# A change to a kernel

A Trainium2 kernel in raw Bass. Each change is traced through the code before it is run; then its result is given, and at the end why.

## The inputs

From the reference program:

~~~python
kernel_name = 'mk_perceiver_d2_seqx_r8_67aae6'
~~~

The reference program's inputs, by name, type and shape:

~~~text
x: float32 [1, 64, 128]
ctx_1024: float32 [1, 6272, 128]
mask_SxS2_ik0: int32 [64, 6272]
L0_xattn_W_q: float32 [128, 1024]
L0_xattn_W_k: float32 [128, 1024]
L0_xattn_W_v: float32 [128, 1024]
L0_xattn_W_o: float32 [1024, 128]
L0_attn_qkv: float32 [384, 128]
L0_attn_wo: float32 [128, 128]
L0_ffn_router_w: float32 [8, 128]
L0_ffn_gate_w: float32 [8, 512, 128]
L0_ffn_up_w: float32 [8, 512, 128]
L0_ffn_down_w: float32 [8, 128, 512]
L1_xattn_Wq: float32 [128, 1024]
L1_xattn_Wk: float32 [128, 1024]
L1_xattn_Wv: float32 [128, 1024]
L1_xattn_Wo: float32 [1024, 128]
L1_xattn_bo: float32 [128]
L1_attn_Wq: float32 [128, 128]
L1_attn_Wk: float32 [128, 128]
L1_attn_Wv: float32 [128, 128]
L1_attn_Wb: float32 [128, 4]
L1_attn_conv_w_q: float32 [128, 4]
L1_attn_conv_w_k: float32 [128, 4]
L1_attn_conv_w_v: float32 [128, 4]
L1_attn_fir_short_w: float32 [4, 32, 5]
L1_attn_fir_long_w: float32 [4, 32, 64]
L1_attn_mlp_w1: float32 [144, 128]
L1_attn_mlp_b1: float32 [128]
L1_attn_mlp_w2: float32 [128, 4]
L1_attn_mlp_b2: float32 [4]
L1_attn_logit_temp: float32 [1]
L1_attn_conv_res_logit: float32 [4]
L1_attn_rms_w: float32 [32]
L1_attn_Wo: float32 [128, 128]
L1_ffn_W_in: float32 [128, 512]
L1_ffn_b_in: float32 [512]
L1_ffn_W_out: float32 [512, 128]
L1_ffn_b_out: float32 [128]
~~~

## The kernel

This version passes the check below. Parts that the changes do not touch are left out, as marked.

~~~python
from contextlib import ExitStack
from functools import partial
import numpy as np
import concourse.bass as bass
from concourse import mybir
P = 128
S = 64
D = 128
H = 16
DK = 64
PAIRS = H // 2
NK = 6272
KT = NK // P
# ... lines 14 to 19 stand in the diff
FF = 512
FT = FF // P
PIECE = EXPERTS * FF // 2
AH, AD = 16, 8
DH, DD = 4, 32
FIR_S, FIR_L, TAPS = 5, 64, 4
LEVELS = 6
BRANCHES = [3, 0, 2, 1]
VALUE_BANKS = ((2, 1), (2, 1), (6, 4))
QK_BANKS = ((0, 1), (4, 5))
GATE_BANKS, DOWN_BANKS = (2, 3, 4, 5), (6, 7, 0, 1)
WARM = [0, 2, 6, 6, 6, 6]
FIR_AT = (18, 22, 27, 32, 37, 42, 47, 50)
FLOOR = 0.08
MASKED = -1e20
MASK_SLOTS = 6
# ... lines 36 to 42 left out
STEPS = CH * RT
BUFS, HALF_BUFS = 4, 5
PV_LAG, ADD_LAG = 5, 6
POOL_FROM = 4
TURN_BANKS, PV_BANKS = (4, 5), (6, 7)
# ... lines 48 to 53 left out
F16 = mybir.dt.float16
# ... lines 55 to 59 left out
for _name, _width in [("ident", P), ("ones", P), ("block32", P), ("later", S), ("upto", S), ("head8", AH),
# ... lines 61 to 72 left out
def constants():
# ... lines 74 to 79 left out
    put("ident", np.eye(P))
# ... lines 81 to 97 left out
def level_masks():
    t = np.zeros((P, LEVELS, S), np.float32)
    u, at = np.arange(P)[:, None] % S, np.arange(S)[None]
    for level in range(LEVELS):
        t[:, level, :] = ((u >> level) + 1 == (at >> level)) * ((at >> level) % 2 == 1)
    return t
def build(nc, dram):
    with ExitStack() as ctx:
        def sb(name, shape, dt=F32):
            return ctx.enter_context(nc.sbuf_tensor(name, shape, dt))
        sems = {}
        def sem(name):
            if name not in sems:
                sems[name] = ctx.enter_context(nc.semaphore(name))
            return sems[name]
        ps = ctx.enter_context(nc.psum_tensor("ps", [P, 8, 512], F32))
# ... lines 114 to 123 stand in the diff
        bound = sb("bound", [P, 2, 5])
        g_scale = sb("g_scale", [P, 2])
        descale = sb("descale", [P, 2])
        ch_scale = sb("ch_scale", [P, 1])
        ch_back = sb("ch_back", [P, 1])
        u_back = sb("u_back", [P, 1])
        shifted = sb("shifted", [P, CH * RT])
        wq = sb("wq", [P, H * DK])
        wkT = sb("wkT", [P, PAIRS, D])
        w_qT = wq[:].rearrange("p (j d) -> p j d", j=PAIRS)
        w_qk = (w_qT, wkT)
        wv = sb("wv", [P, H * DK])
        wo = sb("wo", [P, PAIRS, D])
        a_w = sb("a_w", [P, 4 * D])
        moe = sb("moe", [P, 3 * EXPERTS * FF])
        gateT, upT = moe[:, 0:EXPERTS * FF], moe[:, EXPERTS * FF:2 * EXPERTS * FF]
# ... lines 140 to 149 left out
        ident = C("ident")
        regions = [[moe, EXPERTS * FF, 3 * EXPERTS * FF], [ctxN, 0, KT * D]]
        def late(rows, *shape):
            n = int(np.prod(shape))
            region = next(g for g in regions if g[2] - g[1] >= n)
            v = region[0][0:rows, region[1]:region[1] + n]
            region[1] += n
            return v.rearrange("p (a b) -> p a b", a=shape[0]) if len(shape) > 1 else v
        stats6 = sb("stats6", [P, 6])
        mv = sb("mv", [P, 2])
        veps = sb("veps", [P, 1])
        rstd = sb("rstd", [P, 1])
        xn = sb("xn", [P, D])
        xnT = sb("xnT", [P, P])
        GT_parts = sb("GT_parts", [P, 2, RT * P], F16)
        probs = sb("probs", [P, 4, CK])
        scrap = probs[:, 2:4, :].rearrange("p b k -> p (b k)")
        probsT = sb("probsT", [P, BUFS, CK])
        halves = sb("halves", [P, HALF_BUFS, 2, CK], F16)
# ... lines 169 to 185 stand in the diff
        aqT = probsT[:, 1, 2 * D:3 * D]
        kexp = UT[:].rearrange("p r (a t) -> p (r a) t", a=2)
        sm = probs[:, 0, 0:8 * S].rearrange("p (h t) -> p h t", h=8)
        sm2 = probs[:, 1, 0:8 * S].rearrange("p (h t) -> p h t", h=8)
        smx = sb("smx", [P, 8])
        ssum = sb("ssum", [P, 8])
        PT = probsT[:, 0, 0:4 * P].rearrange("p (j c) -> p j c", j=4)
        rot1 = PT[:, 0:2, :].rearrange("p a b -> p (a b)")
        rot2 = PT[:, 2:4, :].rearrange("p a b -> p (a b)")
        o_s = sb("o_s", [S, D])
        oT = sb("oT", [P, 2, S])
        nlog = sb("nlog", [P, 1])
        eprob = sb("eprob", [P, EXPERTS])
        top8 = sb("top8", [P, 8])
        topi = sb("topi", [P, 8], U32)
# ... lines 201 to 277 left out
        def on_pe(L, n):
            return L == 0 and n % 4 == 3 or n >= STEPS - 3 or n == STEPS - 5
        def on_vector(L, n):
            if L == 0:
                return n in (0, 2) or 4 <= n < 30 and n % 4 == 1 or n == STEPS - 4
            return n % 4 == 3 or n in (0, 1, STEPS - 4)
        def steps_to(L, n):
            return [(l, m) for l in range(L + 1) for m in range(STEPS if l < L else n)]
# ... lines 286 to 291 left out
        def turn_banks(n):
            return {STEPS - 2: (0, 1), STEPS - 1: (2, 3)}.get(n, TURN_BANKS)
# ... lines 294 to 296 left out
            return halves[:, dma_index(L, n) % HALF_BUFS, :, :]
        def turned(L, n, ago=0):
            k = dma_index(L, n) - ago
            return sem(f"turned{k % HALF_BUFS}"), 16 * (k // HALF_BUFS + 1)
        @block.sync
        def _(sp):
            def load(name, dst, src):
                sp.dma_start(dst, dram[src]).then_inc(sem("ld_" + name), 16)
            load("x", x[:], "x")
            load("cst", cst[:], "cst")
            def load_mask(c):
                sp.dma_start(mask_raw(c), dram["mask"][:, c * CK:(c + 1) * CK]).then_inc(sem(f"ld_mask{c}"), 16)
            def load_experts(i):
                part = slice(i * PIECE, (i + 1) * PIECE)
                for name, at in (("gateT", 0), ("upT", 1), ("downT", 2)):
# ... lines 312 to 321 stand in the diff
                sp.wait_ge(*lower_of(L, n))
                if n >= BUFS:
                    sp.wait_ge(sem("pv_done"), L * STEPS + n - BUFS + 1)
                sp.dma_start_transpose(probsT_parts[:, n % BUFS, :, :].rearrange("p h (k r) -> p (h k) r", r=P),
                                       halves_of(L, n).rearrange("p h k -> p (h k)")).then_inc(turned(L, n)[0], 16)
            for c in range(CH):
                keys = slice(c * CK, (c + 1) * CK)
                sp.dma_start(ctxT_raw[:, keys], dram["ctxT"][:, keys]).then_inc(sem(f"ld_ctxT{c}"), 16)
            for c in range(4):
                load_mask(c)
            turn_ctx(0)
            for c in range(4, CH):
                load_mask(c)
            load("par", par[:], "par")
            for n in range(STEPS):
                turn(0, n)
                if n % RT == 3 and n // RT + 1 < CH:
# ... lines 339 to 342 left out
            sp.wait_ge(sem("ctxT_ready"), CH)
            sp.wait_ge(sem("mask_ready"), CH)
            load_experts(0)
            load_experts(1)
            sp.wait_ge(sem("y_ready"), 1)
            load("out1", wv[:], "wv1")
            load("out1", wo[:], "wo1")
            for n in range(STEPS):
# ... lines 351 to 355 left out
            sp.wait_ge(sem("result"), 1)
            sp.dma_start(dram["out"], out_s).then_inc(sem("stored"), 16)
            sp.wait_ge(sem("stored"), 16)
        def flash_pe(pe, L):
            base = L * STEPS
            def score(n):
                c, r, b = n // RT, n % RT, n % 2
                if n >= 2:
                    pe.wait_ge(sem("negmax_ready"), base + n - 1)
# ... lines 365 to 368 left out
                for h, (at, width) in enumerate(((0, 4 * P), (4 * P, CK - 4 * P))):
                    for g_part, c_part in ((0, 0), (0, 1), (1, 0)):
                        keys = 2 * c * CK + c_part * CK + at
                        ins = pe.matmul(ps[:, 2 * b + h, 0:width], GT_parts[:, g_part, r * P:(r + 1) * P],
                                        ctxT_parts[:, keys:keys + width], start=(g_part == 0 and c_part == 0),
                                        stop=(g_part == 1))
                ins.then_inc(sem("scores_ready"), 1)
            def turn(n):
                k = pe_index(L, n)
                pe.wait_ge(sem("exp_done"), base + n + 1)
                if k > 0 and n < STEPS - 2:
                    pe.wait_ge(sem("p_lower"), 2 * k)
                for t in range(TC):
                    ins = pe.transpose(ps[:, turn_banks(n)[t // 4], t % 4 * P:(t % 4 + 1) * P],
                                       probs[:, n % BUFS, t * P:(t + 1) * P], ident)
                    if t == 3:
                        ins.then_inc(sem("p_turned_lo"), 1)
                ins.then_inc(sem("p_turned_hi"), 1)
# ... lines 387 to 393 stand in the diff
                    pe.wait_ge(sem("p_upper"), 2 * pe_index(L, n) + 2)
# ... lines 395 to 405 stand in the diff
            score(1)
            for i in range(STEPS + PV_LAG):
                if i + 2 < STEPS:
                    score(i + 2)
                if 1 <= i < STEPS - 2 and on_pe(L, i - 1):
                    turn(i - 1)
                if i == STEPS + PV_LAG - 1:
                    turn_u_pe(pe, L, range(0, 4))
                if i >= PV_LAG:
                    pv(i - PV_LAG)
                else:
                    stay_warm(pe, 7, 2)
                if i == STEPS - 1:
                    turn(i - 2)
                if STEPS - 1 <= i <= STEPS:
                    turn(i - 1)
        def flash_act(act, L):
            base = L * STEPS
            def exps(n):
                if n >= RT:
                    act.wait_ge(sem("negmax_ready"), base + n + 1)
                    act.activation(alpha[:, n:n + 1], negmax[:, n:n + 1], ACT.Exp,
# ... lines 428 to 434 stand in the diff
                    act.wait_ge(*turned(L, n, HALF_BUFS))
                act.copy(halves_of(L, n)[:, 0, :], probs[:, n % BUFS, :]).then_inc(sem("upper_done"), 1)
            def turned_upper(n):
                k = pe_index(L, n)
                act.wait_ge(sem("p_turned_lo"), k + 1)
                if n >= BUFS:
                    act.wait_ge(sem("pv_done"), base + n - BUFS + 1)
                act.copy(probsT_parts[:, n % BUFS, 0, 0:4 * P], ps[:, turn_banks(n)[0], :]).then_inc(sem("p_upper"), 1)
                act.wait_ge(sem("p_turned_hi"), k + 1)
                act.copy(probsT_parts[:, n % BUFS, 0, 4 * P:CK],
                         ps[:, turn_banks(n)[1], 0:CK - 4 * P]).then_inc(sem("p_upper"), 1)
            for i in range(STEPS + 2):
                if i < STEPS:
                    exps(i)
                if i == 0:
                    upper(0)
                if 2 <= i <= STEPS and not on_pe(L, i - 1):
# ... lines 452 to 458 left out
        def flash_dve(dve, L, aside={}):
            base = L * STEPS
            def maximum(n):
                b = n % 2
                dve.wait_ge(sem("scores_ready"), base + n + 1)
# ... lines 464 to 467 left out
                        dve.wait_ge(sem("p_turned_hi"), pe_index(L, n - BUFS) + 1)
                    else:
                        dve.wait_ge(*lower_of(L, n - BUFS))
                if n >= RT:
                    dve.wait_ge(sem("negmax_ready"), base + n - RT + 1)
                if L == 0:
                    added = maskb[:, n // RT * CK:(n // RT + 1) * CK]
                else:
                    added = zero[:].broadcast_to([P, CK])
                scored = ps[:, 2 * b:2 * b + 2, :].rearrange("p h k -> p (h k)")[:, 0:CK]
                dve.tensor_tensor_reduce(out=probs[:, n % BUFS, :], in0=scored, in1=added,
                                         scale=descale[:, L:L + 1], scalar=negmax[:, n:n + 1], op0=ALU.add,
                                         op1=ALU.min, accum_out=negmax[:, n + RT:n + RT + 1]).then_inc(
                    sem("negmax_ready"), 1)
                dve.wait_ge(sem("negmax_ready"), base + n + 1)
# ... lines 483 to 503 stand in the diff
                    dve.tensor_tensor(probsT_parts[:, n % BUFS, 1, a:a + w], ps[:, turn_banks(n)[part], 0:w],
                                      probsT_parts[:, n % BUFS, 0, a:a + w], ALU.subtract).then_inc(sem("p_lower"), 1)
            for i in range(STEPS + ADD_LAG):
                if i < STEPS:
                    maximum(i)
                if i in aside:
                    aside[i]()
                if 2 <= i < STEPS + 2 and on_vector(L, i - 2) and not on_pe(L, i - 2):
                    lower(dve, L, i - 2)
                if 3 <= i < STEPS + 3 and on_pe(L, i - 3):
                    turned_lower(i - 3)
                if i >= ADD_LAG:
                    add(i - ADD_LAG)
                    if i - ADD_LAG >= (CH - 1) * RT:
                        invert((i - ADD_LAG) % RT)
        def channel_max_dve(dve, chunks):
            for c in chunks:
                dve.wait_ge(sem(f"ld_ctxT{c}"), 16)
                dve.tensor_reduce(ch_amax[:, c:c + 1], ctxT_raw[:, c * CK:(c + 1) * CK], AX, ALU.max,
                                  apply_absolute_value=True).then_inc(sem("ch_max"), 1)
        def channel_scales_dve(dve, seq):
            whole = ch_amax[:, CH + 1:CH + 2]
            dve.wait_ge(sem("ch_max"), CH)
            dve.wait_ge(sem("zeroed"), 1)
            seq(dve.tensor_reduce(whole, ch_amax[:, 0:CH + 1], AX, ALU.max))
# ... lines 529 to 532 left out
            seq(dve.reciprocal(ch_scale[:], whole))
# ... lines 534 to 537 left out
        def ctxT_first_dve(dve, half):
# ... lines 539 to 541 left out
            dve.scalar_tensor_tensor(ctxT_parts[:, CK + half * HALF:CK + (half + 1) * HALF], ctxT_raw[:, keys],
                                     ch_scale[:], ctxT_parts[:, keys], ALU.mult,
                                     ALU.subtract).then_inc(sem("ctxT_ready" if half else "ctxT_lower"), 1)
        def bound_dve(dve, seq, L, total):
            b = bound[:, L, :]
            seq(dve.tensor_copy(b[:, 0:3], total))
# ... lines 548 to 561 left out
        def descale_dve(dve, seq, L, kappa):
            seq(dve.reciprocal(descale[:, L:L + 1], kappa))
# ... lines 564 to 587 left out
        def stay_warm(pe, bank, k):
            for _ in range(k):
                pe.matmul(ps[:, bank, 0:P], ident, ident, start=True, stop=True)
        def norm_pe(pe, i):
# ... lines 592 to 594 left out
            if i < 4:
                pe.transpose(ps[:, 7, 0:P], xn[:], ident).then_inc(sem("ln_turned"), 1)
            else:
                pe.transpose(ps[:, 7, 0:S], xn[0:S, :], C("ident", slice(0, S))[:, 0:S]).then_inc(sem("ln_turned"), 1)
            if i < 5:
                stay_warm(pe, 2, 2)
        def fold_q_pe(pe, i, src):
            if i == 0:
                for j in range(PAIRS):
# ... lines 604 to 608 left out
                for swap in range(2):
                    for k in range(PAIRS // 2):
                        for par_ in range(2):
                            rows, half = slice(par_ * DK, (par_ + 1) * DK), par_ ^ swap
                            j, col = 4 * half + k, k * P + par_ * S
                            ins = pe.matmul(ps[:, 4 + half, col:col + S], wkT[rows, j, :], QT[rows, j, :],
                                            start=True, stop=True)
                            if swap == 0 and k == PAIRS // 2 - 1:
# ... lines 617 to 625 left out
            for half in range(2):
                for k in range(PAIRS // 2):
                    for par_ in range(2):
                        for side in range(2):
                            rows, col = slice(side * S, (side + 1) * S), k * P + par_ * S
                            ins = pe.matmul(ps[rows, 4 + half, col:col + S], w_qk[par_][:, 4 * half + k, rows],
                                            src[:, 0:S], start=True, stop=True)
                ins.then_inc(sem("g_ready"), 1)
        def fold_weights_pe(pe):
            for j in range(PAIRS):
# ... lines 636 to 646 left out
        def fold_q_dve(dve, seq, i):
# ... lines 648 to 661 left out
            if i == 2:
                dve.tensor_scalar(GT[:, 0:4, :].rearrange("p r c -> p (r c)"), ps[:, 4, :], DK ** -0.5, None,
                                  ALU.mult).then_inc(sem("g_copied"), 1)
                return
            seq(dve.tensor_scalar(GT_parts[:, 0, 0:4 * P], ps[:, 4, :], g_scale[:, i:i + 1], None, ALU.mult))
# ... lines 667 to 670 left out
        def g_lower_dve(dve, i, half):
# ... lines 672 to 674 left out
            dve.scalar_tensor_tensor(GT_parts[:, 1, cols], ps[:, 4 + half, :], g_scale[:, i:i + 1],
                                     GT_parts[:, 0, cols], ALU.mult, ALU.subtract).then_inc(sem("g_copied"), 1)
        def channel_sum_act(act, c):
            act.wait_ge(sem(f"ld_ctxT{c}"), 16)
            act.activation(probs[:, c // 4, :], ctxT_raw[:, c * CK:(c + 1) * CK], ACT.Abs,
                           accum_out=ch_amax[:, c:c + 1]).then_inc(sem("ch_max"), 1)
        def fold_q_act(act, i):
            if i == 0:
                loaded(act, "in0")
                act.activation(scrap[:, 0:PAIRS * D], wkT[:].rearrange("p j d -> p (j d)"), ACT.Square,
                               accum_out=squares[:, 0:1])
# ... lines 686 to 690 left out
                act.activation(scrap[:, PAIRS * D:PAIRS * D + PAIRS * S], QT.rearrange("p j s -> p (j s)"), ACT.Square,
                               accum_out=squares[:, 1:2]).then_inc(sem("squares"), 1)
                channel_sum_act(act, 4)
                act.wait_ge(sem("ch_scale"), 1)
                act.activation(ctxT_parts[:, 0:CK], ctxT_raw[:, 0:CK], ACT.Copy,
                               scale=ch_scale[:]).then_inc(sem("ctxT_upper"), 1)
            act.wait_ge(sem("g_ready"), 2 * i + 2)
            if i == 2:
                act.activation(GT[:, 4:8, :].rearrange("p r c -> p (r c)"), ps[:, 5, :], ACT.Copy,
                               scale=DK ** -0.5).then_inc(sem("g_upper"), 1)
                return
            act.wait_ge(sem("g_scale"), i + 1)
            act.activation(GT_parts[:, 0, 4 * P:8 * P], ps[:, 5, :], ACT.Copy,
                           scale=g_scale[:, i:i + 1]).then_inc(sem("g_upper"), 1)
        def project_pe(pe, L, i):
            for j in range(PAIRS):
# ... lines 707 to 719 left out
                if j % (PAIRS // 2) == PAIRS // 2 - 1:
# ... lines 721 to 723 left out
            if i == 1:
                pe.wait_ge(sem("o_copied"), i + 1)
                pe.wait_ge(sem("o_copied_act"), i + 1)
                for k in range(PAIRS // 2):
                    for half in range(2):
                        j = half * PAIRS // 2 + k
                        ins = pe.matmul(ps[half * S:(half + 1) * S, 3, 0:D], OT[:, j, 0, :], wo[:, j, :],
                                        start=(k == 0), stop=(k == PAIRS // 2 - 1))
                ins.then_inc(sem("y_ready"), 1)
                return
            for j in range(PAIRS):
                if j == 0:
                    pe.wait_ge(sem("o_copied"), i + 1)
                if j == PAIRS // 2:
                    pe.wait_ge(sem("o_copied_act"), i + 1)
                if i == 0:
                    ins = pe.matmul(ps[:, 3, 0:D], OT[:, j, :, :].rearrange("p a s -> p (a s)"), wo[:, j, :],
                                    start=(j == 0), stop=(j == PAIRS - 1))
                else:
                    ins = pe.matmul(ps[0:S, 3, 0:D], OT[:, j, 0, :], wo[:, j, :], start=(j == 0),
                                    stop=(j == PAIRS - 1))
            ins.then_inc(sem("y_ready"), 1)
        def output_half(i, half):
            js = slice(half * PAIRS // 2, (half + 1) * PAIRS // 2)
            given = ps[:, VALUE_BANKS[i][half], 0:4 * S].rearrange("p (j s) -> p j s", j=4)
            if i:
                return OT[:, js, 0, :], given
            return OT[:, js, :, :], given.unsqueeze(2).broadcast_to([P, PAIRS // 2, 2, S])
        def project_dve(dve, i):
            dve.wait_ge(sem("o_ready"), 2 * i + 1)
            dve.tensor_copy(*output_half(i, 0)).then_inc(sem("o_copied"), 1)
        def project_act(act, i):
            act.wait_ge(sem("o_ready"), 2 * i + 2)
            act.copy(*output_half(i, 1)).then_inc(sem("o_copied_act"), 1)
        def context_half(half, a):
            js = slice(2 * half, 2 * half + 2)
            return (UT[:].rearrange("p (j a) c -> p j a c", a=2)[:, js, a, :],
                    ps[:, 2 * half + a, 0:2 * P].rearrange("p (j c) -> p j c", j=2))
        def turn_u_pe(pe, L, tiles):
            for r in tiles:
# ... lines 764 to 770 stand in the diff
            dve.wait_ge(sem("ch_back"), 1)
            dve.tensor_scalar(UT[:, RT - 1, :], ps[:, 0, 0:P], u_back[:], None,
                              ALU.mult).then_inc(sem("ut_last"), 1)
# ... lines 774 to 781 stand in the diff
                               scale=u_back[:]).then_inc(sem("ut_copied"), 1)
            for r in range(RT - 2):
                scale(r)
            act.wait_ge(sem("ch_back"), 1)
            copy(0, 0, 4)
            scale(RT - 2)
            scale(RT - 1)
# ... lines 789 to 798 stand in the diff
            fold_q_pe(pe, 0, xnT)
            stay_warm(pe, 6, 12)
            pe.wait_ge(sem("g_copied"), 1)
            flash_pe(pe, 0)
            turn_u_pe(pe, 0, range(4, RT - 1))
            loaded(pe, "out0")
            project_pe(pe, 0, 0)
            loaded(pe, "in1")
            fold_weights_pe(pe)
            norm_pe(pe, 1)
            pe.wait_ge(sem("ln_xnT"), 2)
            loaded(pe, "small_attn")
            pe.wait_ge(sem("w_qk_ready"), 2)
            pe.matmul(ps[:, 0, 0:2 * D], xnT[:], a_w[:, 0:2 * D], start=True, stop=True)
            pe.matmul(ps[:, 1, 0:D], xnT[:], a_w[:, 2 * D:3 * D], start=True, stop=True).then_inc(sem("a_given"), 1)
            stay_warm(pe, 6, 6)
            pe.wait_ge(sem("a_made"), A_MADE["rotated"])
            pe.transpose(ps[:, 2, 0:P], qk[:, 0:D], ident)
            pe.transpose(ps[:, 2, P:2 * P], qk[:, D:2 * D], ident).then_inc(sem("a_given"), 1)
# ... lines 818 to 825 left out
            for j in range(4):
                ins = pe.transpose(ps[:, 4, j * P:(j + 1) * P], sm[:, 2 * j:2 * j + 2, :].rearrange("p a t -> p (a t)"),
                                   ident)
# ... lines 829 to 838 left out
            pe.transpose(ps[:, 6, 0:S], o_s[:], C("ident", slice(0, S))[:, 0:S]).then_inc(sem("a_given"), 1)
# ... lines 840 to 846 left out
            def gate_up(e):
                if e >= 4:
                    pe.wait_ge(sem("m_h"), e - 3)
                for i, w in enumerate((gateT, upT)):
                    for f in range(FT):
                        for side in range(2):
                            at = (e * FT + f) * P + side * S
                            col = (i * FT + f) * S
                            ins = pe.matmul(ps[side * S:(side + 1) * S, GATE_BANKS[e % 4], col:col + S],
                                            w[:, at:at + S], xnT[:, 0:S], start=True, stop=True)
# ... lines 857 to 897 left out
            for half in range(2):
                if half:
                    pe.wait_ge(sem("g_upper"), 3)
                for k in range(RT // 2):
                    for side in range(2):
                        rows = slice(side * S, (side + 1) * S)
                        ins = pe.matmul(ps[rows, 3 - half, k * S:(k + 1) * S], GT[:, half * RT // 2 + k, rows], o1T,
# ... lines 905 to 907 left out
            for f in range(FT):
                ins = pe.transpose(ps[:, 5, f * P:(f + 1) * P], wqi[:, f, :], ident)
            ins.then_inc(sem("f_wturned"), 1)
            stay_warm(pe, 6, 8)
            for half in range(2):
                pe.wait_ge(sem("b_probs"), half + 1)
                for k in range(2):
                    j = 2 * half + k
                    ins = pe.transpose(ps[:, 4 + 3 * half, k * P:(k + 1) * P],
                                       sm[:, 2 * j:2 * j + 2, :].rearrange("p a t -> p (a t)"), ident)
# ... lines 918 to 929 left out
            def conv(i, bank, col):
                for k in range(TAPS):
                    for side in range(2):
                        rows = slice(side * S, (side + 1) * S)
                        ins = pe.matmul(ps[rows, bank, col:col + S], conv_w[:, i, k, rows], xpad[:, k:k + S],
# ... lines 935 to 943 left out
            def by_head(bank, left, right):
                for h in range(DH):
                    dims, side = slice(h * DD, (h + 1) * DD), h // 2
                    ins = pe.matmul(ps[side * S:(side + 1) * S, bank + h % 2, 0:S], left[dims, :], right[dims, :],
# ... lines 948 to 956 left out
            def hop_x(level, right, width):
                for a in range(2):
                    for side in range(2):
                        rows = slice(side * S, (side + 1) * S)
                        ins = pe.matmul(ps[rows, 0, a * width:(a + 1) * width], LT[rows, level, a, :],
                                        right[rows, a, 0:width], start=True, stop=True)
# ... lines 963 to 974 left out
            for side in range(2):
                rows = slice(side * S, (side + 1) * S)
                pe.matmul(ps[rows, 6, 0:S], vpad[rows, FIR_L - 1:], ident[rows, rows], start=True, stop=True)
            for k in range(FIR_S):
                for side in range(2):
                    rows = slice(side * S, (side + 1) * S)
                    at = FIR_L - FIR_S + k
                    ins = pe.matmul(ps[rows, 6, S:2 * S], vpad[rows, at:at + S], fir_short[rows, k, :], start=(k == 0),
# ... lines 983 to 985 left out
            for side in range(2):
                rows = slice(side * S, (side + 1) * S)
                ins = pe.matmul(ps[rows, 5, 0:S], R[rows, :], ident[rows, rows], start=True, stop=True)
# ... lines 989 to 1020 left out
            for a in range(2):
                ins = pe.transpose(ps[0:16, 3, a * P:(a + 1) * P], st[:, a, :, :].rearrange("p b k -> p (b k)"), ident)
# ... lines 1023 to 1037 left out
            for side in range(2):
                rows = slice(side * S, (side + 1) * S)
                ins = pe.matmul(ps[rows, 6, 0:S], om[rows, :], ident[rows, rows], start=True, stop=True)
# ... lines 1041 to 1046 left out
            for i, rows in enumerate((tokens, slice(0, P))):
                n = rows.stop
                pe.wait_ge(sem("f_amx"), i + 1)
                pe.matmul(ps[:, 1 + i, 0:n], amx[rows, :].broadcast_to([n, P]), C("ident", rows)[:, 0:n], start=True,
                          stop=True).then_inc(sem("f_amxb"), 1)
                if i == 0:
                    for side in range(2):
                        half = slice(side * S, (side + 1) * S)
                        pe.matmul(ps[half, 0, 0:S], x[tokens, half], C("ident", tokens)[:, 0:S], start=True, stop=False)
# ... lines 1056 to 1058 left out
                    pe.wait_ge(sem("f_xq"), 1)
                    for f in range(FT):
                        for side in range(2):
                            half = slice(side * S, (side + 1) * S)
                            ins = pe.matmul(ps[half, 3 + f, 0:S], winq[:, f, half], xq, start=True, stop=True)
                        ins.then_inc(sem("f_hidden"), 1)
            pe.wait_ge(sem("f_hq"), 1)
            for f in range(FT):
                for side in range(2):
                    half = slice(side * S, (side + 1) * S)
                    ins = pe.matmul(ps[half, 0, 0:S], wqo[:, f, half], hid[:, f, :], start=False, stop=(f == FT - 1))
            ins.then_inc(sem("f_y"), 1)
        @block.gpsimd
        def _(pool):
            steps = [0]
            def pseq(ins):
# ... lines 1075 to 1083 stand in the diff
            pool.memset(xpad[:, 0:TAPS - 1], 0.0).then_inc(sem("pads"), 1)
            pool.memset(vpad[:, 0:FIR_L - 1], 0.0).then_inc(sem("pads"), 1)
            loaded(pool, "cst")
            norm_pool(pool, 0)
            def mask(c):
                pool.wait_ge(sem(f"ld_mask{c}"), 16)
                pool.tensor_scalar(maskb[:, c * CK:(c + 1) * CK], mask_raw(c), 0.0, MASKED, ALU.is_equal,
                                   ALU.mult).then_inc(sem("mask_ready"), 1)
            def ctxT_upper(c):
                raw = ctxT_raw[:, c * CK:(c + 1) * CK]
                pseq(pool.tensor_tensor(raw, raw, ch_scale[:].broadcast_to([P, CK]), ALU.mult))
                pseq(pool.tensor_copy(ctxT_parts[:, 2 * c * CK:(2 * c + 1) * CK], raw))
            def ctxT_lower(c):
                pool.tensor_tensor(ctxT_parts[:, (2 * c + 1) * CK:(2 * c + 2) * CK], ctxT_raw[:, c * CK:(c + 1) * CK],
                                   ctxT_parts[:, 2 * c * CK:(2 * c + 1) * CK], ALU.subtract).then_inc(
                    sem("ctxT_ready"), 1)
# ... lines 1100 to 1104 left out
            for n in range(STEPS):
# ... lines 1106 to 1109 left out
                c, part = 2 + (n - POOL_FROM) // 6, (n - POOL_FROM) % 6
                if n >= POOL_FROM and c < CH:
                    if part == 0:
                        ctxT_upper(c)
                    if part == 2:
                        ctxT_lower(c)
                    if part == 4:
                        mask(c)
            def quantise_weights(k, stage):
                w, q = ((win, wqi), (wout, wqo))[k]
                up, back = (wsc[:, m, k * FT:(k + 1) * FT].unsqueeze(2).broadcast_to([P, FT, D]) for m in range(2))
                if stage == 0:
                    pool.wait_ge(sem("f_scales"), 1)
                    pseq(pool.tensor_tensor(q, w[:], up, ALU.mult))
                elif stage == 1:
                    pseq(pool.tensor_scalar(q, q, ROUND, ROUND, ALU.add, ALU.subtract))
                elif stage == 2:
                    pseq(pool.tensor_scalar(q, q, -128.0, 127.0, ALU.max, ALU.min))
# ... lines 1128 to 1138 stand in the diff
                if i == 3:
                    pool.wait_ge(sem("m_down"), EXPERTS // 2)
                    for n in range(STEPS):
                        if not on_pe(1, n) and not on_vector(1, n):
                            lower(pool, 1, n)
                        if 12 <= n < 28 and n % 2 == 0:
                            quantise_weights((n - 12) // 8, (n - 12) // 2 % 4)
                        if n == 30:
                            pool.tensor_copy(LT.rearrange("p l a t -> p (l a) t"),
                                             C("pairs")[:, 0:S].unsqueeze(1).broadcast_to([P, 2 * LEVELS, S])).then_inc(
                                sem("d_lt_ident"), 1)
                    loaded(pool, "delta", "conv")
                    pool.wait_ge(sem("o1T_ready"), 1)
                    pool.tensor_tensor(conv_w, conv_w, d_w[:, 0:3 * D].rearrange("p (i d) -> p i d", i=3).unsqueeze(
                        2).broadcast_to([P, 3, TAPS, D]), ALU.mult).then_inc(sem("d_convw"), 1)
            pool.wait_ge(sem("d_msq"), 1)
# ... lines 1155 to 1157 left out
        def _(act):
# ... lines 1159 to 1166 left out
            act.wait_ge(sem("cleared"), 3)
# ... lines 1168 to 1172 left out
            seq(act.activation(scrap[:, 0:PAIRS * D], wq[:], ACT.Square, accum_out=squares[:, 3:4]))
            act.activation(scrap[:, 0:PAIRS * D], wkT[:].rearrange("p j d -> p (j d)"), ACT.Square,
                           accum_out=squares[:, 4:5]).then_inc(sem("squares"), 1)
            act.wait_ge(sem("a_shifted"), 1)
            act.activation(sm, sm2, ACT.Exp, scale=float(1.0 / np.sqrt(AD))).then_inc(sem("a_exp"), 1)
# ... lines 1178 to 1181 left out
            seq(act.activation(tmpp[:, 1:2], tmpp[:, 0:1], ACT.Exp, scale=-1.0))
# ... lines 1183 to 1190 left out
            act.activation(sres[:, 1, :], W("res"), ACT.Exp, scale=-1.0).then_inc(sem("d_early"), 1)
            loaded(act, "delta")
            act.activation(w1s[:], w1s[:], ACT.Copy, scale=C("w1scale", slice(0, 16))).then_inc(sem("d_early"), 1)
# ... lines 1194 to 1218 left out
            act.activation(tb, ps[:, 1, S:2 * S], ACT.Tanh, scale=0.5).then_inc(sem("d_act"), 1)
# ... lines 1220 to 1244 left out
            act.activation(gsm, gsm, ACT.Exp, scale=rtemp[:]).then_inc(sem("d_gexp"), 1)
# ... lines 1246 to 1251 left out
        def _(dve):
# ... lines 1253 to 1260 left out
            dve.wait_ge(sem("cleared"), 3)
# ... lines 1262 to 1277 left out
            seq(dve.tensor_tensor(vblk[:], ps[:, 1, 0:D].rearrange("p (j a d) -> p j a d", j=PAIRS, a=2),
                                  C("half").unsqueeze(1).unsqueeze(3).broadcast_to([P, PAIRS, 2, AD]), ALU.mult))
# ... lines 1280 to 1292 left out
            def normalise(exp_name, name):
                dve.wait_ge(sem(exp_name), 1)
                seq(dve.tensor_reduce(ssum[:], sm, AX, ALU.add))
                seq(dve.reciprocal(smx[:], ssum[:]))
                dve.tensor_tensor(sm, sm, smx[:].unsqueeze(2).broadcast_to([P, 8, S]),
                                  ALU.mult).then_inc(sem(name), 1)
            shift("a_shifted")
# ... lines 1300 to 1320 left out
            seq(dve.reciprocal(pairsum[:, 1:2], pairsum[:, 0:1]))
# ... lines 1322 to 1338 left out
            seq(dve.reciprocal(coef[:], meanw[:]))
# ... lines 1340 to 1364 left out
                seq(dve.tensor_tensor(x[:], x[:], W("bo"), ALU.add))
            def weight_max(i, w):
                loaded(dve, "ffn")
                seq(dve.tensor_reduce(wamx[:, i * FT:(i + 1) * FT], w[:], AX, ALU.max, apply_absolute_value=True))
            def weight_scales():
                seq(dve.tensor_scalar(wamx[:], wamx[:], 1e-8, None, ALU.max))
                seq(dve.reciprocal(wsc[:, 0, :], wamx[:]))
                seq(dve.tensor_scalar(wsc[:, 0, :], wsc[:, 0, :], 127.0, None, ALU.mult))
                dve.reciprocal(wsc[:, 1, :], wsc[:, 0, :]).then_inc(sem("f_scales"), 1)
            def residual_gate():
                dve.wait_ge(sem("d_early"), D_EARLY["res"])
                seq(dve.tensor_scalar(sres[:, 1, :], sres[:, 1, :], 1.0, None, ALU.add))
                seq(dve.reciprocal(sres[:, 2, :], sres[:, 1, :]))
            def temperature():
                dve.wait_ge(sem("d_ln"), 1)
# ... lines 1380 to 1386 stand in the diff
            project_dve(dve, 1)
            turn_u_dve(dve, 1)
            dve.wait_ge(sem("y_ready"), 2)
            dve.tensor_tensor(o1, o1, ps[:, 3, 0:D], ALU.add).then_inc(sem("o1_ready"), 1)
            dve.wait_ge(sem("o1_turned"), 1)
            dve.tensor_copy(o1T, ps[:, 7, 0:S]).then_inc(sem("o1T_ready"), 1)
            fold_q_dve(dve, seq, 2)
            for half in range(2):
                dve.wait_ge(sem("b_scores"), half + 1)
                dve.tensor_reduce(smx[:, 4 * half:4 * half + 4],
                                  ps[:, 3 - half, 0:4 * S].rearrange("p (h t) -> p h t", h=4), AX, ALU.max,
                                  negate=True).then_inc(sem("b_max"), 1)
            for half in range(2):
                rs = slice(4 * half, 4 * half + 4)
                dve.wait_ge(sem("b_exp"), half + 1)
                seq(dve.tensor_reduce(ssum[:, rs], sm[:, rs, :], AX, ALU.add))
                seq(dve.reciprocal(ssum[:, rs], ssum[:, rs]))
# ... lines 1404 to 1423 left out
            seq(dve.reciprocal(rn[:, 1, :], rn[:, 1, :]))
# ... lines 1425 to 1430 left out
            def pair(level, given):
                mask = levels[:, level, :].bitcast(I32).unsqueeze(1).broadcast_to([P, 2, S])
                dve.copy_predicated(LT[:, level, :, :], mask, given).then_inc(sem("d_lt"), 1)
# ... lines 1434 to 1443 left out
            def center(b):
                for one in range(b.start, b.stop):
                    c, g = (t[:, one, :].rearrange("p (h d) -> p h d", h=2) for t in (cen, br))
                    total = st[:, :, one, 0].unsqueeze(2).broadcast_to([P, 2, DD])
                    ins = dve.scalar_tensor_tensor(c, total, -1.0 / DD, g, ALU.mult, ALU.add)
# ... lines 1449 to 1458 left out
            seq(dve.reciprocal(rn[:, 0, :], rn[:, 0, :]))
# ... lines 1460 to 1476 left out
            for i, (b, name, bank) in enumerate(((delta, "o", 2), (long, "long", 7))):
                dve.wait_ge(sem("d_given"), D_GIVEN[name])
                dve.tensor_copy(br[:, b, :].rearrange("p b c -> p (b c)"), ps[:, bank, 0:S]).then_inc(
# ... lines 1480 to 1501 left out
            seq(dve.reciprocal(gmx[:, 1, :], gmx[:, 0, :]))
# ... lines 1503 to 1523 left out
            def quantise(i, amax_of, src, dst, name):
# ... lines 1525 to 1530 left out
                seq(dve.reciprocal(qs[:, 1:2], qs[:, 0:1]))
# ... lines 1532 to 1540 left out
def kernel(**inputs):
# ... lines 1542 to 1544 left out
    def rows(name, width):
        return np.broadcast_to(a[name].reshape(1, width), (P, width))
# ... lines 1547 to 1598 left out
~~~

## The check

Each version is built for the chip and then run in the instruction-level simulator with its race detector on. The run must end, and the outputs must be finite and agree with the reference within bounds. A version can fail by a data race, a semaphore race, a deadlock, NaN or inf, wrong values, a read of memory that it has not written, or a refusal by the build. The simulator fills memory that was never written with NaN and refuses most reads of bytes that still belong to an earlier tile.

## Change 1, to the kernel above

~~~diff
--- before.py
+++ after.py
@@ -14,6 +14,7 @@
 CH = 7
 TC = KT // CH
 CK = TC * P
+CTX_PAD, CTX_PITCH, UW = 16, 16 + 2 * D, D + 2
 HALF = CK // 2
 RT = H * S // P
 EXPERTS = 8
@@ -114,10 +115,11 @@
         cst = sb("cst", [P, CONST_W])
         par = sb("par", [P, PARAM_W])
         x = sb("x", [P, D])
-        ctxN = sb("ctxN", [P, KT * D])
+        ctxN = sb("ctxN", [P, (KT * CTX_PITCH + CTX_PAD) // 2])
         ctxT_parts = sb("ctxT_parts", [P, 2 * NK], F16)
         maskb = sb("maskb", [P, NK], BF16)
         ctxN_parts = ctxN[:].bitcast(F16)
+        ctxN_tiles = ctxN_parts[:, 0:KT * CTX_PITCH].rearrange("p (t e) -> p t e", e=CTX_PITCH)
         zero = sb("zero", [P, 1], BF16)
         ch_amax = sb("ch_amax", [P, CH + 2])
         squares = sb("squares", [P, 5])
@@ -169,17 +171,17 @@
         probsT_parts = probsT[:].rearrange("p b k -> p (b k)").bitcast(F16).rearrange("p (b h k) -> p b h k", b=4, h=2)
         negmax = sb("negmax", [P, (CH + 1) * RT])
         alpha = sb("alpha", [P, CH * RT])
-        chunksum = sb("chunksum", [P, CH * RT])
-        den = sb("den", [P, RT])
         rden = sb("rden", [P, RT])
-        U = sb("U", [P, RT, D])
-        GT = U
+        U = sb("U", [P, 2 * RT * UW])
+        U_blocks = U[:].rearrange("p (b r e) -> p b r e", b=2, r=RT)
+        GT = U[:, 0:RT * D].rearrange("p (r c) -> p r c", r=RT)
+        den_diag = GT_parts[:].rearrange("p h c -> p (h c)").bitcast(F32).rearrange("p (r c) -> p r c", r=RT)
         UT = sb("UT", [P, RT, P])
         def mask_raw(c):
             if c < MASK_SLOTS:
                 return moe[:, NK + c * CK:NK + (c + 1) * CK].bitcast(I32)
             return UT[:].rearrange("p r c -> p (r c)")[:, 0:CK].bitcast(I32)
-        OT = sb("OT", [P, PAIRS, 2, S])
+        OT = U[:, RT * UW:RT * UW + PAIRS * 2 * S].rearrange("p (j a s) -> p j a s", j=PAIRS, a=2)
         QT = OT[:, 0:4, :, :].rearrange("p j a s -> p (j a) s")
         qk = probsT[:, 1, 0:2 * D]
         vblk = sb("vblk", [P, PAIRS, 2, AD])
@@ -312,10 +314,11 @@
                     sp.dma_start(moe[:, (2 * at + i) * PIECE:(2 * at + i + 1) * PIECE],
                                  dram[name][:, part]).then_inc(sem("ld_experts"), 16)
             def turn_ctx(c):
-                part = slice(2 * c * CK, 2 * (c + 1) * CK)
                 sp.wait_ge(sem("ctxT_ready"), c + 1)
-                sp.dma_start_transpose(ctxN_parts[:, part].rearrange("p (t d) -> p t d", d=P),
-                                       ctxT_parts[:, part]).then_inc(sem(f"ctxN{c % 2}"), 16)
+                for part in range(2):
+                    sp.dma_start_transpose(
+                        ctxN_tiles[:, c * TC:(c + 1) * TC, CTX_PAD + part * D:CTX_PAD + (part + 1) * D],
+                        ctxT_parts[:, (2 * c + part) * CK:(2 * c + part + 1) * CK]).then_inc(sem(f"ctxN{c % 2}"), 16)
             def turn(L, n):
                 if on_pe(L, n):
                     return
@@ -387,7 +390,7 @@
             def pv(n):
                 c, b, bank = n // RT, n % BUFS, PV_BANKS[n % len(PV_BANKS)]
                 if L == 0 and n % RT == 0:
-                    pe.wait_ge(sem(f"ctxN{c % 2}"), 16 * (c // 2 + 1))
+                    pe.wait_ge(sem(f"ctxN{c % 2}"), 32 * (c // 2 + 1))
                 if n >= len(PV_BANKS):
                     pe.wait_ge(sem("u_added"), base + n - len(PV_BANKS) + 1)
                 if on_pe(L, n):
@@ -395,11 +398,11 @@
                     pe.wait_ge(sem("p_lower"), 2 * pe_index(L, n) + 2)
                 else:
                     pe.wait_ge(*turned(L, n))
-                for p_part, c_part in ((0, 0), (0, 1), (1, 0)):
+                for p_part, width in ((0, 2 * UW), (1, UW)):
                     for k in range(TC):
-                        at = 2 * c * CK + c_part * CK + k * D
-                        ins = pe.matmul(ps[:, bank, 0:D], probsT_parts[:, b, p_part, k * P:(k + 1) * P],
-                                        ctxN_parts[:, at:at + D], start=(p_part == 0 and c_part == 0 and k == 0),
+                        at = (c * TC + k) * CTX_PITCH + CTX_PAD - 2
+                        ins = pe.matmul(ps[:, bank, 0:width], probsT_parts[:, b, p_part, k * P:(k + 1) * P],
+                                        ctxN_parts[:, at:at + width], start=(p_part == 0 and k == 0),
                                         stop=(p_part == 1 and k == TC - 1))
                 ins.then_inc(sem("pv_done"), 1)
             score(0)
@@ -428,7 +431,7 @@
                                    bias=negmax[:, n + RT:n + RT + 1], scale=-1.0)
                 act.wait_ge(sem("shifted"), base + n + 1)
                 act.activation(probs[:, n % BUFS, :], probs[:, n % BUFS, :], ACT.Exp, bias=shifted[:, n:n + 1],
-                               scale=-1.0, accum_out=chunksum[:, n:n + 1]).then_inc(sem("exp_done"), 1)
+                               scale=-1.0).then_inc(sem("exp_done"), 1)
             def upper(n):
                 act.wait_ge(sem("exp_done"), base + n + 1)
                 if dma_index(L, n) >= HALF_BUFS:
@@ -483,21 +486,19 @@
                 dve.tensor_scalar(shifted[:, n:n + 1], negmax[:, n + RT:n + RT + 1], PROB_LOG, None,
                                   ALU.add).then_inc(sem("shifted"), 1)
             def add(n):
-                r = n % RT
+                total = U_blocks[:, :, n % RT, :]
+                given = ps[:, PV_BANKS[n % len(PV_BANKS)], 0:2 * UW].rearrange("p (b e) -> p b e", b=2)
+                dve.wait_ge(sem("pv_done"), base + n + 1)
+                if n < RT:
+                    dve.tensor_copy(total, given).then_inc(sem("u_added"), 1)
+                    return
                 dve.wait_ge(sem("exp_done"), base + n + 1)
-                if n >= RT:
-                    dve.wait_ge(sem("den_added"), base + n - RT + 1)
-                dve.tensor_scalar(den[:, r:r + 1], den[:, r:r + 1], alpha[:, n:n + 1], chunksum[:, n:n + 1],
-                                  ALU.mult, ALU.add).then_inc(sem("den_added"), 1)
-                dve.wait_ge(sem("pv_done"), base + n + 1)
-                if n >= RT:
-                    dve.wait_ge(sem("u_added"), base + n - RT + 1)
-                dve.scalar_tensor_tensor(U[:, r, :], U[:, r, :], alpha[:, n:n + 1],
-                                         ps[:, PV_BANKS[n % len(PV_BANKS)], 0:D], ALU.mult, ALU.add).then_inc(
+                dve.wait_ge(sem("u_added"), base + n - RT + 1)
+                dve.scalar_tensor_tensor(total, total, alpha[:, n:n + 1], given, ALU.mult, ALU.add).then_inc(
                     sem("u_added"), 1)
             def invert(r):
-                dve.wait_ge(sem("den_added"), base + (CH - 1) * RT + r + 1)
-                dve.reciprocal(rden[:, r:r + 1], den[:, r:r + 1]).then_inc(sem("den_inverted"), 1)
+                dve.wait_ge(sem("u_added"), base + (CH - 1) * RT + r + 1)
+                dve.reciprocal(rden[:, r:r + 1], U_blocks[:, 0, r, 1:2]).then_inc(sem("den_inverted"), 1)
             def turned_lower(n):
                 for part, (a, w) in enumerate(((0, 4 * P), (4 * P, CK - 4 * P))):
                     dve.wait_ge(sem("p_upper"), 2 * pe_index(L, n) + part + 1)
@@ -764,7 +765,9 @@
                 pe.wait_ge(sem("u_scaled"), L * RT + r + 1)
                 bank = 0 if r == RT - 1 else 4 + r // 4
                 col = 0 if r == RT - 1 else r % 4 * P
-                ins = pe.transpose(ps[:, bank, col:col + P], U[:, r, :], ident)
+                pe.matmul(ps[:, bank, col:col + P], U_blocks[:, 0, r, 2:UW], den_diag[:, r, :], start=True, stop=False)
+                ins = pe.matmul(ps[:, bank, col:col + P], U_blocks[:, 1, r, 0:D], den_diag[:, r, :], start=False,
+                                stop=True)
             ins.then_inc(sem("u_turned"), 1)
         def turn_u_dve(dve, L):
             dve.wait_ge(sem("u_turned"), 3 * L + 3)
@@ -774,8 +777,7 @@
         def turn_u_act(act, L):
             def scale(r):
                 act.wait_ge(sem("den_inverted"), L * RT + r + 1)
-                act.wait_ge(sem("u_added"), L * STEPS + (CH - 1) * RT + r + 1)
-                act.activation(U[:, r, :], U[:, r, :], ACT.Copy, scale=rden[:, r:r + 1]).then_inc(sem("u_scaled"), 1)
+                act.activation(den_diag[:, r, :], ident, ACT.Copy, scale=rden[:, r:r + 1]).then_inc(sem("u_scaled"), 1)
             def copy(half, a, b):
                 act.wait_ge(sem("u_turned"), 3 * L + half + 1)
                 act.activation(UT[:, a:b, :].rearrange("p r c -> p (r c)"), ps[:, 4 + half, 0:(b - a) * P], ACT.Copy,
@@ -789,10 +791,9 @@
             copy(1, 4, RT - 1)
         @block.tensor
         def _(pe):
-            pe.wait_ge(sem("cleared"), 2)
+            pe.wait_ge(sem("cleared"), 1)
             for _ in range(12):
-                pe.matmul(ps[:, 6, :], U[:, 0, :].bitcast(F16)[:, 0:P],
-                          U[:].rearrange("p r d -> p (r d)").bitcast(F16)[:, 0:4 * P], start=True, stop=True)
+                pe.matmul(ps[:, 6, :], U[:].bitcast(F16)[:, 0:P], U[:].bitcast(F16)[:, 0:4 * P], start=True, stop=True)
             loaded(pe, "cst", "in0")
             norm_pe(pe, 0)
             pe.wait_ge(sem("ln_xnT"), 1)
@@ -1075,9 +1076,9 @@
                 steps[0] += 1
                 ins.then_inc(sem("pool_step"), 1)
                 pool.wait_ge(sem("pool_step"), steps[0])
-            pool.memset(alpha[:, 0:RT], 0.0)
-            pool.memset(den[:], 0.0).then_inc(sem("cleared"), 1)
-            pool.memset(U[:], 0.0).then_inc(sem("cleared"), 1)
+            pool.memset(U[:, 0:RT * D], 0.0).then_inc(sem("cleared"), 1)
+            pool.memset(ctxN_tiles[:, :, 0:CTX_PAD], 1.0)
+            pool.memset(ctxN_parts[:, KT * CTX_PITCH:], 1.0).then_inc(sem("cleared"), 1)
             pool.memset(negmax[:, 0:RT], 3e38).then_inc(sem("cleared"), 1)
             pool.memset(ch_amax[:, CH:CH + 1], 1e-20)
             pool.memset(zero[:], 0.0).then_inc(sem("zeroed"), 1)
@@ -1128,11 +1129,6 @@
                 else:
                     pool.tensor_tensor(q, q, back, ALU.mult).then_inc(sem("f_wq"), 1)
             for i in range(1, 5):
-                if i == 2:
-                    pool.wait_ge(sem("u_turned"), 3)
-                    pool.wait_ge(sem("a_shifted"), 1)
-                    pool.memset(den[:], 0.0).then_inc(sem("cleared"), 1)
-                    pool.memset(U[:], 0.0).then_inc(sem("cleared"), 1)
                 if i == 3:
                     bound_pool(pool, 1)
                 norm_pool(pool, i)
@@ -1380,7 +1376,6 @@
                 seq(dve.scalar_tensor_tensor(tmpp[:, 3:4], W("temp"), 0.0, tmpp[:, 2:3], ALU.max, ALU.add))
                 seq(dve.tensor_scalar(tmpp[:, 3:4], tmpp[:, 3:4], 1e-6, None, ALU.add))
                 seq(dve.reciprocal(rtemp[:], tmpp[:, 3:4]))
-            dve.wait_ge(sem("cleared"), 5)
             dve.wait_ge(sem("zeroed"), 1)
             flash_dve(dve, 1, {0: partial(g_lower_dve, dve, 1, 1), 2: keep_o1, 4: partial(weight_max, 0, win), 6: partial(weight_max, 1, wout),
                                8: weight_scales, 20: residual_gate, 22: temperature})
~~~

### Trace

1. The hunks in order.
 - Constants: `CTX_PITCH` = 272, `CTX_PAD` = 16, `UW` = 130.
 - `ctxN`: grows, with a tiled fp16 view.
 - `chunksum`, `den`: dropped. `U` becomes 2080 floats viewed as `U_blocks` [2, 8, 130]. `GT` and `OT` become views of `U`; `den_diag` is a view of `GT_parts`.
 - `turn_ctx`: two transposes per chunk on `ctxN{c % 2}`.
 - `pv`: waits 32 per chunk; widths 260 and 130; banks 6 and 7.
 - `exps`: no `accum_out`.
 - `add`, `invert`: a copy for n < 8; the denominator comes from `U`.
 - `turn_u_pe`: two matmuls in place of a transpose.
 - `turn_u_act`: builds `den_diag`.
 - PE warm-up: `cleared` 1, reads `U`.
 - Pool memsets: new set. The second clearing of `U` and `den` is removed, with its waits.
 - DVE: `cleared` 5 wait removed.

2. Sizes. KT = 49, so 49*272 = 13328 fp16 elements plus 16 gives 13344, or 6672 floats (was 6272). `U` grows by 1056 floats and `OT` frees 1024; `chunksum` and `den` free 64. Net growth is 400 + 1056 - 1024 - 64 = 368 floats, 1472 bytes per partition. The total cannot be formed.

3. Layout of one key tile t. Elements t*272+0..15 are ones, +16..143 the upper part, +144..271 the lower part. `at` = t*272+14 with width 260 reads two ones, 128 upper, 128 lower, then elements 272 and 273, the next tile's ones. For t = 48 these are 13328 and 13329, inside the final pad. Block 0 is [1, 1, upper] and block 1 is [lower, 1, 1]. The second pass, width 130, adds p_lower times [1, 1, upper]. So `U_blocks[:, 0, r, 1:2]` holds the sum of both probability parts, and `2:UW` and `0:D` are the two context sums. The indices agree.

4. Who writes the pads? `pool.memset(ctxN_tiles[:, :, 0:CTX_PAD], 1.0)` carries no increment; the final-pad memset after it does, then `negmax`. Each Q7 core works through instructions in order, and completion needs all eight cores, so `cleared` at 2 implies both pad writes. The Vector queue waits `cleared` 3 before its layer work, and `pv` waits on `turned` or `p_lower`, which descend from that work. Closed. The pads persist into layer 1: the transposes write only from offset 16 of each tile. Other users of `ctxN` could come only through `late`, whose writes are partly left out; the old layer 1 also read all of its 6272 floats.

5. Could a transpose of chunk c+1 collide with the extra two elements read by the last tile of chunk c? The read ends at 273 relative to that tile; the DMA starts at 288. Disjoint. The pad memsets precede any transpose: `channel_scales_dve` waits `zeroed`, which the Pool increments after the pads, and `ctxT_ready` follows the channel scale.

6. Legality of the transposes. Source [128, 896], destination [128, 7, 128] fp16, pitch 544 bytes = 17*32; the starts 32 and 288 bytes are multiples of 32. The base of `ctxN` is unmoved by the diff, and its growth of 1600 bytes is 50*32, so later tensors keep their alignment. Both DMAs are on the SP queue, one stream, so the Trainium skill's (DMA: Bandwidth & Descriptors) warning about two transposing streams does not apply.

7. Semaphore `ctxN0`: chunks 0, 2, 4, 6 each add 32. Chunk 0 waits 32, needing both full increments. Can chunk 2 add early? Its transposes are issued after n = 11 of the SP loop; `turn(0, 10)` has waited `pv_done` 7, so `pv(0)` had passed its wait. Chunk 6 waits 128 = 32*4. Likewise `ctxN1`, chunk 5: 96. Closed.

8. PSUM of `pv`: 260 floats is 1040 bytes, one bank. The first matmul has start and covers all 260 columns; later ones accumulate, and the second pass touches 130. Columns 130..259 never see `stop=True`. Does that matter? The PSUM page says `last_mm` has no observable effect; the sums are complete at `pv_done`, and the next group in the bank starts with start=True after `u_added`. Numerically closed; whether the simulator checks stop flags is not stated.

9. `add`: n = 0..7 waits `pv_done` and copies [128, 2, 130] from bank 6 or 7. For n = 8, `exp_done` covers `alpha[:, 8]`, written earlier on ACT, and `u_added` base+1 covers the copied row. n = 55 waits base+48. The only PSUM input of `scalar_tensor_tensor` is `given`. `alpha[:, 0:RT]` has no remaining printed reader, so its missing memset is harmless. `invert(r)` waits base+48+r+1, exactly its own add. The copy also makes the layer 1 clearing needless.

10. `den_diag` over `GT_parts`: 2*1024 fp16 is 4096 bytes, 8*128 floats. Is a score still reading when ACT writes tile 0? The write waits `den_inverted`, which needs `pv_done` for n = 48. On PE, i = 53 issues `score(55)` and then `pv(48)`. Matmuls complete in program order (the Trainium skill, TensorE: Matmul & The Clock Gate), so all scores are finished. At n = 47 this would not hold; at 48 it does. The layer 1 refill of `GT_parts` follows `g_ready`, issued on PE after layer 0's `turn_u_pe`. Closed.

11. `turn_u_pe`: lhsT is U [row, d], rhs is diag(1/den), so the output is [d, row] scaled. The second matmul adds the lower part. Start for a later tile clears bits of finished tiles only; no group stays open. `u_scaled` comes after `den_inverted`, itself after the `U` write on DVE, so the removed `u_added` wait on ACT is carried. Banks 4 and 5 were last turned into for n = 53; `pv(53)` waited `p_lower`, so DVE had finished reading them.

12. `OT` sits at `U` columns 1040..2063, over block 1. `QT` occupies 1040..1551 in layer 0's fold; its PE and ACT reads precede the scores through `g_scale` and `squares`, hence precede `add(0)`. The bound's wait on `squares` is left out. In projection, OT half 0 covers block-1 rows 0..3, half 1 rows 3..7. `project_dve` waits `o_ready` 2i+1, after PE tiles 0..6; tile 7 lies only in half 1, whose ACT write waits 2i+2, after head pairs needing the last `UT` tile. The exact place of tile 7's turn is left out in `project_pe`. Layer 1's `add(0)` waits its own `pv_done`, after PE's reads of `OT` for `y_ready`. `GT` is columns 0..1023, clear of `OT`.

13. Counts of `cleared`: `U` 1, pads 2, `negmax` 3. PE waits 1 for its zeroed columns 0..255 floats; ACT and DVE wait 3; no printed wait for 5 remains. No wait is left short. The removed Pool waits on `u_turned` and `a_shifted` guarded only the removed memsets as printed.

14. No fault found. The riskiest access is ACT's overwrite of `GT_parts` by `den_diag`, closed by `score(i + 2)` standing before `pv(i - PV_LAG)` at i = 53. What remains is the unprinted SBUF total, the hidden place of tile 7 and the missing stop on half the columns. The forecast is a pass.

Verdict before the run: it passes the check (chance of passing: 82 in 100).

### Result

The version passed the check. It also gave the right result on a Trainium2 chip.

## Why change 1 passed

A near version deadlocked:

~~~text
DeadlockException: Deadlock detected!
simulate(): machine quiescent with 50 timeline(s) still parked — deadlock:
  core 0 I-228: parked on SemWait { wait: SyncWait { sync_type: semaphore, id: 119, ant_name: Some("lower_dve"), wait_mode: sem_ge_imm, wait_value: Some(11), wait_reg: None }, receive_overhead_ns: 0 }
  core 0 I-2320: parked on SemWait { wait: SyncWait { sync_type: semaphore, id: 153, ant_name: Some("negmax_ready"), wait_mode: sem_ge_imm, wait_value: Some(57), wait_reg: None }, receive_overhead_ns: 29 }
~~~

From that version to this one:

~~~diff
--- before.py
+++ after.py
@@ -1130,6 +1130,4 @@
                     pool.tensor_tensor(q, q, back, ALU.mult).then_inc(sem("f_wq"), 1)
             for i in range(1, 5):
-                if i == 2:
-                    pool.wait_ge(sem("a_shifted"), 1)
                 if i == 3:
                     bound_pool(pool, 1)
@@ -1379,5 +1377,4 @@
                 seq(dve.tensor_scalar(tmpp[:, 3:4], tmpp[:, 3:4], 1e-6, None, ALU.add))
                 seq(dve.reciprocal(rtemp[:], tmpp[:, 3:4]))
-            dve.wait_ge(sem("cleared"), 5)
             dve.wait_ge(sem("zeroed"), 1)
             flash_dve(dve, 1, {0: partial(g_lower_dve, dve, 1, 1), 2: keep_o1, 4: partial(weight_max, 0, win), 6: partial(weight_max, 1, wout),
~~~

The change most easily breaks at its count of `cleared`. The kernel before the change reached 5 through the start-up memsets, 3 increments, and the Pool's layer 1 clearing of `den` and `U`, 2 more. That clearing supplied the last 2 increments that `dve.wait_ge(sem("cleared"), 5)` needed there. Change 1 drops the clearing, since `dve.tensor_copy(total, given)` starts each total afresh, and it also drops the wait. Only 3 increments remain, and every printed wait asks for 1 or 3.

The near version kept the wait for 5, while its `if i == 2:` block held only a wait on `a_shifted` and no memset. The Vector queue therefore stops just before `flash_dve(dve, 1, ...)`. The message fits: `negmax_ready` 57 is 56 steps of layer 0 plus the first `maximum` of layer 1. `lower_dve` 11 is likely the first Vector lowering of layer 1, as `on_vector` without `on_pe` picks 10 steps in layer 0. The two printed entries are downstream; the wait on `cleared` itself is not printed.

The deciding rule comes from the code: a wait must not exceed the increments left. The values hold too: the ones beside each context tile give the denominator in column 1 of block 0, and `den_diag` replaces `GT_parts` only after `score(55)`, which precedes `pv(48)`.

The trace in hindsight. The forecast was right. Step 13 decided it: it counted 3 increments of `cleared` and saw that no printed wait for 5 remains. Step 10 closed the other main risk.

The recounts agree: growth of 1472 bytes, reads ending at element 13329, `ctxN0` reaching 128, and `GT_parts` and `den_diag` both 4096 bytes.

Step 7 relied on the unprinted call of `turn_ctx` in the SP loop, step 12 on the unprinted waits around `QT` and tile 7, and step 4 in part on the users of `late`.

The result settles the SBUF total and, for the simulator, the missing `stop` on columns 130 to 259, tile 7's place, and the removed Pool waits on `u_turned` and `a_shifted`. The chip run gave the right result as well.

To carry over. When a change removes memsets that increment a semaphore, recount the increments that remain and compare them with every wait on that semaphore on the other engines. Also check that the first write of each later pass overwrites what the memset used to clear.
